# A change to a kernel

A Trainium2 kernel in raw Bass. Each change is traced through the code before it is run; then its result is given, and at the end why.

## The inputs

From the reference program:

~~~python
kernel_name = 'mk_adj_preln_d4_adj_r2_dc1f47'
~~~

The reference program's inputs, by name, type and shape:

~~~text
x: float32 [16, 512, 256]
adj: float32 [16, 512, 512]
L0_gnn_W1: float32 [512, 256]
L0_gnn_b1: float32 [512]
L0_gnn_gamma: float32 [512]
L0_gnn_beta: float32 [512]
L0_gnn_W2: float32 [256, 512]
L0_gnn_b2: float32 [256]
L1_gnn_Wv: float32 [256, 256]
L1_gnn_bv: float32 [256]
L1_gnn_aw: float32 [512, 1]
L1_gnn_ab: float32 [1]
L1_gnn_Wk: float32 [3, 256, 256]
L1_gnn_bk: float32 [3, 256]
L2_gnn_Wp: float32 [8, 256, 32]
L2_gnn_bp: float32 [8, 32]
L2_gnn_C: float32 [8, 32, 32]
L3_gnn_kernel: float32 [256, 256]
~~~

## The kernel

This version passes the check below. Parts that the changes do not touch are left out, as marked.

~~~python
from contextlib import ExitStack
import concourse.bass as bass
from concourse import mybir
F32 = mybir.dt.float32
F32R = mybir.dt.float32r
ALU = mybir.AluOpType
ACT = mybir.ActivationFunctionType
P = 128
EPS = 1e-5
SLOPE = 0.2
class Signal:
    def __init__(self, sem, per, step=1):
        self.sem, self.per, self.step = sem, per, step
    def after(self, b, k, ago=0):
        return b * (self.per * self.step) + (k - ago * self.per) * self.step
class Chain(Signal):
    def begin(self):
        self.n = 0
# ... lines 19 to 23 left out
def seen(b, ago):
    return not (isinstance(b, int) and b < ago)
def graph_layers(nc, x, adj, adjT, W1T, b1, gamma, beta, W2T, b2, WvT, bv, aw, ab, Wk, bk, Wp, bp, CT, K3, out):
    G, N, D = x.shape
# ... lines 28 to 30 left out
    HEADS = 2 * 4
    KH = D // HEADS
    UNITS = 2 * NT
    assert NT == 4 and DT == 2 and KH == 32 and DH == 512
    with ExitStack() as ctx:
        def sb(name, shape, dt=F32):
            return ctx.enter_context(nc.sbuf_tensor(name, shape, dt))
        def sem(name):
            return ctx.enter_context(nc.semaphore(name))
        x_in = sb("x_in", [P, NT, D])
        xf = sb("xf", [P, NT, D])
        adj_n = sb("adj_n", [P, NT, N])
        rows = sb("rows", [P, NT, N])
        wrow = sb("wrow", [P, N])
        inc_n = sb("inc_n", [P, NT, N], F32R)
        inc_t = sb("inc_t", [P, NT, N], F32R)
        hf = sb("hf", [P, NT, D])
        m1 = sb("m1", [P, 2, NT, D], F32R)
        m2 = sb("m2", [P, 2, NT * D], F32R)
        uz = sb("uz", [P, 2, 2 * N], F32R)
        at = sb("at", [P, NT, N])
        xb = sb("xb", [P, NT, D])
        hb = sb("hb", [P, NT, D])
        xp_n = sb("xp_n", [P, NT, D])
        xp_s = sb("xp_s", [P, 2, 2 * N], F32R)
        xc_s = sb("xc_s", [P, 2, 2 * N], F32R)
# ... lines 57 to 62 stand in the diff
        wk = sb("wk", [P, 2, DT, 2 * D], F32R)
        wq = sb("wq", [P, 2, DT, D + 2], F32R)
        v1 = sb("v1", [P, 2, DT, P], F32R)
# ... lines 66 to 85 left out
        bns_f = sb("bns_f", [P, NT, 6])
        mean_f = sb("mean_f", [P, 3, NT])
        tmp_f = sb("tmp_f", [P, 2, NT])
        var_f = sb("var_f", [P, 3, NT])
        rstd_f = sb("rstd_f", [P, 3, NT])
        bns_b = sb("bns_b", [P, NT, 6])
        mean_b = sb("mean_b", [P, 2, NT])
        tmp_b = sb("tmp_b", [P, 2, NT])
        var_b = sb("var_b", [P, 2, NT])
        rstd_b = sb("rstd_b", [P, 2, NT])
        msum = sb("msum", [P, NT])
        mask = sb("mask", [P, NT])
        ring_f = [ctx.enter_context(nc.psum_tensor(f"ring_f{i}", [P, N], F32)) for i in range(3)]
        ring_b = [ctx.enter_context(nc.psum_tensor(f"ring_b{i}", [P, 2, N], F32)) for i in range(2)]
        pv_acc = ctx.enter_context(nc.psum_tensor("pv_acc", [P, N], F32))
        T_M, T_U, T_CONV, T_ZT, T_XW, T_M2, T_Y, T_HT, T_SJ, T_Q, T_TT, T_R, T_X2 = (
            0, 2, 4, 8, 12, 14, 16, 18, 20, 21, 25, 29, 31)
        FRONT_TILES = 33
        H_M, H_U, H_ZT, H_XW, H_M2, H_HT, H_Q, H_TT, H_R = 0, 2, 4, 8, 10, 12, 14, 18, 22
        B_HT, B_XP, B_XC, B_XN, B_S, B_OT, B_TT, B_O = 0, 1, 2, 3, 4, 20, 21, 22
        BACK_TILES = 23
        def drained_at(tile):
            return tile + 1 if tile < T_SJ else tile
        def back_drained_at(tile):
            return {B_HT: 1, B_XC: 2, B_OT: 19, B_TT: 20}.get(tile, tile - B_S + 3)
        x_loaded = Signal(sem("x_loaded"), 1, 16)
        adj_loaded = Signal(sem("adj_loaded"), 1, 16)
        adjt_loaded = Signal(sem("adjt_loaded"), 1, 16)
        wrow_loaded = Signal(sem("wrow_loaded"), 1, 16)
        at_loaded = Signal(sem("at_loaded"), 1, 16)
        stk_p_loaded = Signal(sem("stk_p_loaded"), 16, 16)
        stk_c_loaded = Signal(sem("stk_c_loaded"), 16, 16)
        stored = Signal(sem("stored"), 1, 16)
        inc_made = Signal(sem("inc_made"), 2)
        var_made = Signal(sem("var_made"), 3)
        normed = Signal(sem("normed"), 2)
        h_hi_made = Signal(sem("h_hi_made"), 1)
        z_made = Signal(sem("z_made"), NT)
        si_made = Signal(sem("si_made"), NT)
        leaky_made = Signal(sem("leaky_made"), NT)
        trans_made = Signal(sem("trans_made"), NT)
# ... lines 127 to 132 stand in the diff
        dve_f = Chain(sem("dve_f"), 17)
        dve_b = Chain(sem("dve_b"), 6)
        h_made = Signal(sem("h_made"), 2)
# ... lines 136 to 141 left out
        hi_b_made = Signal(sem("hi_b_made"), 3)
        copied_b = Signal(sem("copied_b"), 3)
        tanh_made = Signal(sem("tanh_made"), 2 * UNITS)
        xh_copied = Signal(sem("xh_copied"), 2)
        rstd_made = Signal(sem("rstd_made"), 3)
        h_lo_made = Signal(sem("h_lo_made"), 1)
        xh_sum = Signal(sem("xh_sum"), 2)
        rstd_b_made = Signal(sem("rstd_b_made"), 2)
        xp_lo_made = Signal(sem("xp_lo_made"), 1)
        y_made = Signal(sem("y_made"), 1)
        full = Signal(sem("full"), FRONT_TILES)
        full_b = Signal(sem("full_b"), BACK_TILES)
        pv_made = Signal(sem("pv_made"), UNITS)
        par_loaded = sem("par_loaded")
        const_made = sem("const_made")
        set_dve = sem("set_dve")
        set_pe = sem("set_pe")
        PARAM_LOADS = 20
# ... lines 160 to 211 stand in the diff
            def load_x(b):
                sp.dma_start(x_in[:], nat(x[b])).then_inc(x_loaded.sem, 16)
            def load_adj(b):
                sp.dma_start(adj_n[:], nat(adj[b])).then_inc(adj_loaded.sem, 16)
            def load_wrow(b):
                sp.dma_start(wrow[:], adj[b][0:1, :].broadcast_to([P, N])).then_inc(wrow_loaded.sem, 16)
            def load_adjt(b):
                sp.dma_start(rows[:], nat(adjT[b])).then_inc(adjt_loaded.sem, 16)
            def load_at(b):
                sp.dma_start(at[:], nat(adjT[b])).then_inc(at_loaded.sem, 16)
# ... lines 222 to 230 left out
            with nc.allow_non_contiguous_dma(reason="parameter vectors as columns, once"):
# ... lines 232 to 244 left out
                    (ct[:], CT.rearrange("t p n -> p t n")),
                    (xh_t[0:64, 0, 0:256], bk[0:1, :].broadcast_to([64, D])),
                    (xh_t[0:64, 0, 256:512], bk[1:2, :].broadcast_to([64, D])),
# ... lines 248 to 308 stand in the diff
            pool.memset(ident[:], 0.0).then_inc(const_made, 1)
            pool.memset(mhalf[:], -0.5).then_inc(const_made, 1)
            pool.wait_ge(const_made, 2)
# ... lines 312 to 350 stand in the diff
                act.wait_ge(full.sem, full.after(b, tile + 1))
                src = ring_f[tile % 3]
                if scale is None:
                    act.activation(dst, src[:], ACT.Copy).then_inc(hi_made.sem, 1)
            def hi_scaled(b, k, tile, dst_tile, dst_of):
                act.wait_ge(full.sem, full.after(b, tile + 1))
                for i in range(2):
                    t = 2 * k + i
# ... lines 359 to 371 stand in the diff
            def f_conv1(b):
                for i in range(NT):
                    act.wait_ge(drained.sem, drained.after(b, drained_at(T_CONV + i)))
                    act.activation(rows[:, i], rows[:, i], ACT.Relu).then_inc(relu_made.sem, 1)
            def f_zT(b):
                for k in range(HT_):
                    hi(b, H_ZT + k, T_ZT + k, uz[:].rearrange("p a n -> p (a n)")[:, k * N:(k + 1) * N])
            def f_xw(b):
                for k in range(2):
                    hi(b, H_XW + k, T_XW + k, m1[:, 0, 2 * k:2 * k + 2].rearrange("p t d -> p (t d)"))
            def f_m2(b):
                for k in range(2):
                    hi_scaled(b, k, T_M2 + k, None, lambda t: m2[:, 0, t * D:(t + 1) * D])
            def f_hT(b):
                for c in range(2):
                    hi(b, H_HT + c, T_HT + c, uz[:, 0, c * N:(c + 1) * N])
            def f_q(b):
                act.wait_ge(full.sem, full.after(b, T_SJ + 1))
                act.activation(wrow[:], ring_f[T_SJ % 3][:], ACT.Copy).then_inc(sj_copied.sem, 1)
                for i in range(NT):
                    tile = T_Q + i
                    act.wait_ge(full.sem, full.after(b, tile + 1))
                    act.activation(m1[:, 0, i], ring_f[tile % 3][:, 0:D], ACT.Copy).then_inc(hi_made.sem, 1)
            def f_alpha(b):
                act.wait_ge(sj_copied.sem, sj_copied.after(b, 1))
                for i in range(NT):
                    act.wait_ge(si_made.sem, si_made.after(b, i + 1))
                    act.activation(rows[:, i], wrow[:], ACT.Identity, bias=si[:, i:i + 1], scale=1.0)\
                       .then_inc(e_made.sem, 1)
                for i in range(NT):
                    act.wait_ge(leaky_made.sem, leaky_made.after(b, i + 1))
                    act.activation(rows[:, i], rows[:, i], ACT.Exp).then_inc(exp_made.sem, 1)
            def f_tt(b):
                for j in range(NT):
                    hi(b, H_TT + j, T_TT + j, inc_n[:, j])
            def f_r(b):
                for k in range(2):
                    hi(b, H_R + k, T_R + k, m2[:, 0, k * 2 * D:(k + 1) * 2 * D])
            pair = lambda tile: ring_b[tile % 2]
            def k_norm2(b):
                act.wait_ge(normed_b.sem, normed_b.after(b, 1, ago=1))
                act.activation(hb[:], hb[:], ACT.Relu).then_inc(h_b_made.sem, 1)
            def k_hT(b):
                act.wait_ge(full_b.sem, full_b.after(b, B_HT + 1, ago=1))
                act.activation(stk_c[:, 0:2], pair(B_HT)[:], ACT.Copy).then_inc(hi_b_made.sem, 1)
            def k_xp(b):
                act.wait_ge(full_b.sem, full_b.after(b, B_XP + 1, ago=1))
# ... lines 419 to 422 left out
            def k_xc(b):
# ... lines 424 to 432 left out
            def k_unit(b, u):
                for half in range(2):
                    act.wait_ge(drained_b.sem, drained_b.after(b, back_drained_at(B_S + 2 * u + half), ago=1))
                    v = att[:, u % 2, 2 * half:2 * half + 2]
                    act.activation(v, v, ACT.Tanh).then_inc(tanh_made.sem, 1)
                if u == 4:
                    xh_copy(b, 0)
            def k_outT(b):
                xh_copy(b, 1)
            def k_norm3(b):
                act.wait_ge(normed_b.sem, normed_b.after(b, 2, ago=1))
                for i in range(NT):
                    ins = act.activation(hb[:, i], hb[:, i], ACT.Relu, accum_out=msum[:, i:i + 1])
                ins.then_inc(h_b_made.sem, 1)
            def k_ax(b):
                act.wait_ge(full_b.sem, full_b.after(b, B_TT + 1, ago=1))
                act.activation(stk_c[:, 0:2], pair(B_TT)[:], ACT.Copy).then_inc(hi_b_made.sem, 1)
            def k_out(b):
# ... lines 451 to 468 stand in the diff
            def step(ins, now=False):
                n_set[0] += 1
                ins.then_inc(set_dve, 1)
                if now:
                    dve.wait_ge(set_dve, n_set[0])
            stage, stage2 = att[:].rearrange("p a h n -> p (a h n)"), hb[:].rearrange("p t d -> p (t d)")
            ones, aw1_bc, bet_bc = xp_n[:, 0, 0:P], xp_n[:, 0, P:2 * P], xp_n[:, 1]
            step(dve.memset(ones, 1.0), now=True)
# ... lines 477 to 523 left out
            def stats(chain, b, ago, src, width, bns, mean, var, tmp, ready, given=None):
                if given is None:
                    for i in range(NT):
                        given = dve.bn_stats(bns[:, i], src[:, i])
                chain.link(given)
                here(chain, b, ago)
                dve.tensor_tensor(mean, bns[:, :, 1], bns[:, :, 4], ALU.add)
                dve.tensor_tensor(tmp[:, 0], bns[:, :, 1], bns[:, :, 4], ALU.subtract)
                chain.link(dve.tensor_tensor(tmp[:, 1], bns[:, :, 2], bns[:, :, 5], ALU.add))
                here(chain, b, ago)
                dve.tensor_scalar(mean, mean, 0.5, None, ALU.mult)
                dve.tensor_tensor(tmp[:, 0], tmp[:, 0], tmp[:, 0], ALU.mult)
                chain.link(dve.tensor_scalar(tmp[:, 1], tmp[:, 1], 1.0 / width, EPS, ALU.mult, ALU.add))
                here(chain, b, ago)
                dve.scalar_tensor_tensor(var, tmp[:, 0], 0.25, tmp[:, 1], ALU.mult, ALU.add)\
                   .then_inc(ready.sem, 1)
            def lo(b, k, tile, dst, hi_part):
                dve.wait_ge(hi_made.sem, hi_made.after(b, k + 1))
                dve.tensor_tensor(dst, ring_f[tile % 3][:], hi_part.bitcast(F32), ALU.subtract)\
                   .then_inc(drained.sem, 1)
            def lo_scaled(b, k, h, tile, dst_of, hi_of):
                dve.wait_ge(hi_made.sem, hi_made.after(b, h + 1))
                for i in range(2):
                    t = 2 * k + i
# ... lines 548 to 566 stand in the diff
                dve_f.link(dve.reciprocal(be[:], cnt[:]))
            def f_dn(b):
                dve.wait_ge(wrow_loaded.sem, wrow_loaded.after(b, 1))
                for i in range(NT):
                    ins = dve.scalar_tensor_tensor(rows[:, i], adj_n[:, i], 0.0, wrow[:], ALU.not_equal, ALU.mult,
                                                   accum_out=dsum[:, i:i + 1])
                dve_f.link(ins)
                here(dve_f, b)
                dve_f.link(dve.tensor_scalar(dmax[:], dsum[:], 1e-37, None, ALU.max))
                here(dve_f, b)
# ... lines 577 to 599 stand in the diff
                def node_stats(i):
                    dve.wait_ge(relu_made.sem, relu_made.after(b, i + 1))
                    return dve.bn_stats(bns_f[:, i], rows[:, i])
                for i in range(NT):
                    tile = T_CONV + i
                    dve.wait_ge(full.sem, full.after(b, tile + 1))
                    dve.scalar_tensor_tensor(rows[:, i], ring_f[tile % 3][:], dn[:, i:i + 1], b1_bc[:], ALU.mult,
                                             ALU.add).then_inc(drained.sem, 1)
# ... lines 608 to 610 left out
            def f_zT(b):
                dve.wait_ge(rstd_made.sem, rstd_made.after(b, 2))
                for i in range(NT):
                    dve.tensor_scalar(rows[:, i], rows[:, i], mean_f[:, 1, i:i + 1], rstd_f[:, 1, i:i + 1],
                                      ALU.subtract, ALU.mult).then_inc(z_made.sem, 1)
# ... lines 616 to 618 left out
            def f_xw(b):
# ... lines 620 to 622 left out
            def f_m2(b):
# ... lines 624 to 638 left out
            def f_norm1(b):
                dve.wait_ge(rstd_made.sem, rstd_made.after(b, 3))
                for i in range(NT):
                    ins = dve.tensor_scalar(hf[:, i], xf[:, i], mean_f[:, 2, i:i + 1], rstd_f[:, 2, i:i + 1],
                                            ALU.subtract, ALU.mult)
                ins.then_inc(normed.sem, 1)
            def f_hT(b):
                for c in range(2):
                    lo(b, H_HT + c, T_HT + c, uz[:, 1, c * N:(c + 1) * N], uz[:, 0, c * N:(c + 1) * N])
            def f_q(b):
                for i in range(NT):
                    tile = T_Q + i
                    dve.wait_ge(hi_made.sem, hi_made.after(b, H_Q + i + 1))
                    dve.tensor_scalar(si[:, i:i + 1], ring_f[tile % 3][:, D:D + 1], cst, None, ALU.add)\
# ... lines 653 to 663 stand in the diff
                                                   accum_out=rs[:, i:i + 1])
                dve_f.link(ins)
                here(dve_f, b)
# ... lines 667 to 672 stand in the diff
                       .then_inc(trans_made.sem, 1)
                dve_f.end()
            def f_tt(b):
                for j in range(NT):
                    lo(b, H_TT + j, T_TT + j, inc_t[:, j], inc_n[:, j])
            def f_r(b):
                for k in range(2):
# ... lines 680 to 708 stand in the diff
                   .then_inc(drained_b.sem, 1)
            def k_xp(b):
                if seen(b, 2):
                    dve.wait_ge(stk_p_loaded.sem, stk_p_loaded.after(b, 16, ago=2))
                dve.wait_ge(copied_b.sem, copied_b.after(b, 1, ago=1))
                dve.tensor_copy(xp_s[:, 0], att[:, 0, 0:2].rearrange("p t n -> p (t n)")).then_inc(xp_hi_made.sem, 1)
            def k_xc(b):
                dve.wait_ge(hi_b_made.sem, hi_b_made.after(b, 2, ago=1))
                dve.tensor_tensor(xc_s[:, 1], pair(B_XC)[:].rearrange("p t n -> p (t n)"), xc_s[:, 0].bitcast(F32),
                                  ALU.subtract).then_inc(drained_b.sem, 1)
            def k_unit(b, u):
                t = u % NT
                if u == 0:
# ... lines 722 to 727 stand in the diff
                    tile = B_S + 2 * u + half
                    dve.wait_ge(full_b.sem, full_b.after(b, tile + 1, ago=1))
                    dve.tensor_tensor(att[:, u % 2, 2 * half:2 * half + 2], pair(tile)[:],
# ... lines 731 to 736 stand in the diff
                    ins = dve.scalar_tensor_tensor(v, pair(B_OT)[:, g].rearrange("p (t d) -> p t d", t=NT), 0.0, v,
                                                   ALU.max, ALU.add)
                ins.then_inc(drained_b.sem, 1)
                dve.wait_ge(drained_b.sem, drained_b.after(b, back_drained_at(B_OT), ago=1))
# ... lines 741 to 761 stand in the diff
                for n, (lhsT, rhs) in enumerate(pairs):
                    ins = pe.matmul(dst, lhsT, rhs, start=(n == 0), stop=(n == len(pairs) - 1),
                                    skip_group_check=True)
                return ins
            def three(lh, ll, rh, rl):
                return [(lh, rh), (lh, rl), (ll, rh)]
            stage, stage2 = att[:].rearrange("p a h n -> p (a h n)"), hb[:].rearrange("p t d -> p (t d)")
# ... lines 769 to 780 left out
            products(ring_b[0][:, 0, 0:2], [(ones, bva)]).then_inc(set_pe, 1)
            pe.wait_ge(set_dve, SET_DONE)
            def bank(b, tile):
# ... lines 784 to 790 left out
                return ring_f[tile % 3]
            def bank_b(b, tile):
                before, ago = (tile - 2, 1) if tile >= 2 else ({0: B_O, 1: B_TT}[tile], 2)
                if before in (B_XP, B_XN, B_O):
                    if seen(b, ago):
                        pe.wait_ge(copied_b.sem, copied_b.after(b, {B_XP: 1, B_XN: 2, B_O: 3}[before], ago=ago))
                else:
                    if seen(b, ago):
# ... lines 799 to 819 stand in the diff
                for i in range(NT):
                    ps = bank(b, T_CONV + i)
# ... lines 822 to 825 left out
                    products(ps[:], pairs).then_inc(full.sem, 1)
            def f_zT(b):
                pe.wait_ge(z_made.sem, z_made.after(b, NT))
                for k in range(HT_):
                    ps = bank(b, T_ZT + k)
                    for i in range(NT):
                        ins = pe.transpose(ps[:, i * P:(i + 1) * P], rows[:, i, k * P:(k + 1) * P], ident[:])
                    ins.then_inc(full.sem, 1)
            def f_xw(b):
                pe.wait_ge(drained.sem, drained.after(b, drained_at(T_ZT + 3)))
                zh, zl = (a[:].rearrange("p a n -> p (a n)") for a in (uz, m2))
                for q in range(2):
                    ps = bank(b, T_XW + q)
# ... lines 839 to 955 left out
            def k_unit(b, u):
                g, t = divmod(u, NT)
                if u == 0:
                    pe.wait_ge(stk_p_loaded.sem, stk_p_loaded.after(b, 16, ago=1))
                    pe.wait_ge(stk_c_loaded.sem, stk_c_loaded.after(b, 16, ago=1))
                for half in range(2):
                    ps = bank_b(b, B_S + 2 * u + half)
                    for k in range(2):
                        h = 4 * g + 2 * half + k
                        ins = products(ps[:, k], [(stk_p[:, h, t * P:(t + 1) * P], stk_c[:, h])])
                    ins.then_inc(full_b.sem, 1)
                if u:
                    attend(b, u - 1)
            def k_outT(b):
                attend(b, UNITS - 1)
                ps = bank_b(b, B_OT)
# ... lines 972 to 975 left out
                ins.then_inc(full_b.sem, 1)
            def k_ax(b):
                pe.wait_ge(h_b_made.sem, h_b_made.after(b, 2, ago=1))
                ps = bank_b(b, B_TT)
                for c in range(DT):
                    ins = products(ps[:, c], [(hb[:, t, c * P:(c + 1) * P], at[:, t]) for t in range(NT)])
                ins.then_inc(full_b.sem, 1)
            def k_out(b):
                pe.wait_ge(drained_b.sem, drained_b.after(b, back_drained_at(B_TT), ago=1))
                ps = bank_b(b, B_O)
                for i in range(NT):
                    pairs = []
                    for c in range(DT):
                        v = slice(i * P, (i + 1) * P)
# ... lines 990 to 1002 stand in the diff
    from concourse.bass_utils import run_bass_kernel_spmd
    a = {k: np.asarray(v) for k, v in inputs.items()}
# ... lines 1005 to 1030 left out
~~~

## The check

Each version is built for the chip and then run in the instruction-level simulator with its race detector on. The run must end, and the outputs must be finite and agree with the reference within bounds. A version can fail by a data race, a semaphore race, a deadlock, NaN or inf, wrong values, a read of memory that it has not written, or a refusal by the build. The simulator fills memory that was never written with NaN and refuses most reads of bytes that still belong to an earlier tile.

## Change 1, to the kernel above

~~~diff
--- before.py
+++ after.py
@@ -57,6 +57,7 @@
         stk_p = sb("stk_p", [P, HEADS, N], F32R)
         stk_c = sb("stk_c", [P, HEADS, N], F32R)
         att = sb("att", [P, 2, 4, N])
+        y_part = att[:, 1, 0:2].rearrange("p t (u d) -> p (t u) d", d=D)
         xh_t = sb("xh_t", [P, 2, N])
         w1 = sb("w1", [P, 2, DT, DH], F32R)
         w2 = sb("w2", [P, 2, HT_, D], F32R)
@@ -127,6 +128,7 @@
         drained = Signal(sem("drained"), FRONT_TILES - 1)
         var_b_made = Signal(sem("var_b_made"), 2)
         normed_b = Signal(sem("normed_b"), 2)
+        x_kept = Signal(sem("x_kept"), 1)
         xp_hi_made = Signal(sem("xp_hi_made"), 1)
         mask_made = Signal(sem("mask_made"), 1)
         drained_b = Signal(sem("drained_b"), 20)
@@ -160,52 +162,14 @@
         SET_DONE = 50
         BE_LINK = 5
         block = ctx.enter_context(nc.Block())
-        def run_steps(front, back):
-            f = front if front else (lambda step: None)
-            k = back if back else (lambda step: None)
-            f("prep")
-            k("stats2")
-            f("norm0")
-            k("norm2")
-            k("hT")
-            f("m")
-            k("xp")
-            f("u")
-            k("xc")
-            f("conv1")
-            k("unit0")
-            f("zT")
-            k("unit1")
-            f("xw")
-            k("unit2")
-            f("m2")
-            k("unit3")
-            f("y")
-            k("unit4")
-            f("norm1")
-            k("unit5")
-            f("hT")
-            f("q")
-            k("unit6")
-            f("alpha")
-            k("unit7")
-            f("tt")
-            k("outT")
-            f("r")
-            k("norm3")
-            k("ax")
-            k("out")
-            f("x2")
-        def program(engine, front_steps, back_steps):
-            def front(b):
-                return lambda step: front_steps[step](b) if step in front_steps else None
-            def back(b):
-                return lambda step: back_steps[step](b) if step in back_steps else None
-            run_steps(front(0), None)
-            run_steps(front(1), back(1))
-            with engine.Fori(2, G) as b:
-                run_steps(front(b), back(b))
-            run_steps(None, back(G))
+        def all_turns(engine, turn):
+            turn(-1, front=False, back=False)
+            turn(0, back=False)
+            turn(1)
+            with engine.Fori(2, G - 1) as b:
+                turn(b)
+            turn(G - 1, ahead=False)
+            turn(G, front=False, ahead=False)
         @block.sync
         def _(sp):
             nat = lambda a: a.rearrange("(t p) n -> p t n", p=P)
@@ -248,61 +212,46 @@
                 ):
                     sp.dma_start(dst, src).then_inc(par_loaded, 16)
                 sp.dma_start(xh_t[0:64, 1, 0:256], bk[2:3, :].broadcast_to([64, D])).then_inc(par_loaded, 16)
-            def prefetch(b):
-                def x_next():
+            def stack(b, dst, src, part, group, loaded):
+                for h in range(4):
+                    sp.dma_start(
+                        dst[32 * group:32 * group + 32, h:HEADS:4, :].bitcast(F32),
+                        src[32 * h:32 * h + 32, part, :].rearrange("p (t n) -> p t n", t=2).bitcast(F32),
+                    ).then_inc(loaded.sem, 16)
+            def stacks(b):
+                if seen(b, 2):
+                    sp.wait_ge(full_b.sem, full_b.after(b, B_S + 2 * UNITS, ago=2))
+                sp.wait_ge(xp_hi_made.sem, xp_hi_made.after(b, 1, ago=1))
+                stack(b, stk_p, xp_s, 0, 0, stk_p_loaded)
+                stack(b, stk_p, xp_s, 0, 2, stk_p_loaded)
+                sp.wait_ge(xp_lo_made.sem, xp_lo_made.after(b, 1, ago=1))
+                stack(b, stk_p, xp_s, 1, 1, stk_p_loaded)
+                stack(b, stk_p, xp_s, 1, 3, stk_p_loaded)
+                sp.wait_ge(hi_b_made.sem, hi_b_made.after(b, 2, ago=1))
+                stack(b, stk_c, xc_s, 0, 0, stk_c_loaded)
+                stack(b, stk_c, xc_s, 0, 1, stk_c_loaded)
+                sp.wait_ge(drained_b.sem, drained_b.after(b, back_drained_at(B_XC), ago=1))
+                stack(b, stk_c, xc_s, 1, 2, stk_c_loaded)
+                stack(b, stk_c, xc_s, 1, 3, stk_c_loaded)
+            def turn(b, front=True, back=True, ahead=True):
+                if back:
+                    stacks(b)
+                if front and ahead:
                     sp.wait_ge(xh_sum.sem, xh_sum.after(b, 1))
                     load_x(b + 1)
-                def wrow_adj_next():
                     sp.wait_ge(leaky_made.sem, leaky_made.after(b, NT))
                     load_wrow(b + 1)
                     sp.wait_ge(trans_made.sem, trans_made.after(b, NT))
                     load_adj(b + 1)
-                def adjt_next():
                     sp.wait_ge(full.sem, full.after(b, T_TT + NT))
                     load_adjt(b + 1)
-                return {"conv1": x_next, "tt": wrow_adj_next, "r": adjt_next}
-            def stacks(b):
-                def place(dst, src, part, group, sig):
-                    for h in range(4):
-                        sp.dma_start(
-                            dst[32 * group:32 * group + 32, h:HEADS:4, :].bitcast(F32),
-                            src[32 * h:32 * h + 32, part, :].rearrange("p (t n) -> p t n", t=2).bitcast(F32),
-                        ).then_inc(sig.sem, 16)
-                if seen(b, 2):
-                    sp.wait_ge(full_b.sem, full_b.after(b, B_S + 2 * UNITS, ago=2))
-                sp.wait_ge(xp_hi_made.sem, xp_hi_made.after(b, 1, ago=1))
-                place(stk_p, xp_s, 0, 0, stk_p_loaded)
-                place(stk_p, xp_s, 0, 2, stk_p_loaded)
-                sp.wait_ge(xp_lo_made.sem, xp_lo_made.after(b, 1, ago=1))
-                place(stk_p, xp_s, 1, 1, stk_p_loaded)
-                place(stk_p, xp_s, 1, 3, stk_p_loaded)
-                sp.wait_ge(hi_b_made.sem, hi_b_made.after(b, 2, ago=1))
-                place(stk_c, xc_s, 0, 0, stk_c_loaded)
-                place(stk_c, xc_s, 0, 1, stk_c_loaded)
-                sp.wait_ge(drained_b.sem, drained_b.after(b, back_drained_at(B_XC), ago=1))
-                place(stk_c, xc_s, 1, 2, stk_c_loaded)
-                place(stk_c, xc_s, 1, 3, stk_c_loaded)
-            def store(b):
-                sp.wait_ge(full_b.sem, full_b.after(b, B_TT + 1, ago=1))
-                if not (isinstance(b, int) and b == G):
-                    load_at(b)
-                sp.wait_ge(y_made.sem, y_made.after(b, 1, ago=1))
-                sp.dma_start(nat(out[b - 1]), hb[:]).then_inc(stored.sem, 16)
-            def turn(b, has_front=True, has_back=True, has_next=True):
-                nxt = prefetch(b) if has_next else {}
-                if has_back:
-                    stacks(b)
-                for step in ("conv1", "tt", "r"):
-                    if step in nxt:
-                        nxt[step]()
-                if has_back:
-                    store(b)
-            turn(0, has_back=False)
-            turn(1)
-            with sp.Fori(2, G - 1) as b:
-                turn(b)
-            turn(G - 1, has_next=False)
-            turn(G, has_next=False)
+                if back:
+                    if front:
+                        sp.wait_ge(full_b.sem, full_b.after(b, B_TT + 1, ago=1))
+                        load_at(b)
+                    sp.wait_ge(y_made.sem, y_made.after(b, 1, ago=1))
+                    sp.dma_start(nat(out[b - 1]), xb[:]).then_inc(stored.sem, 16)
+            all_turns(sp, turn)
             sp.wait_ge(stored.sem, 16 * G)
         @block.gpsimd
         def _(pool):
@@ -312,39 +261,48 @@
             pool.affine_select(out=ident[:], in_=ident[:], compare_op=ALU.not_equal, fill=1.0, base=0,
                                pattern=[[-1, P]], channel_multiplier=1).then_inc(const_made, 1)
             pool.wait_ge(par_loaded, 16 * PARAM_LOADS)
-            def rstd(b, k):
-                pool.wait_ge(var_made.sem, var_made.after(b, k + 1))
+            def rstd(b, k, ago=0):
+                pool.wait_ge(var_made.sem, var_made.after(b, k + 1, ago))
                 pool.tensor_tensor(rstd_f[:, k], var_f[:, k], mhalf[:], ALU.pow).then_inc(rstd_made.sem, 1)
             def rstd_back(b, k):
                 pool.wait_ge(var_b_made.sem, var_b_made.after(b, k + 1, ago=1))
                 pool.tensor_tensor(rstd_b[:, k], var_b[:, k], mhalf[:], ALU.pow).then_inc(rstd_b_made.sem, 1)
-            def f_norm0(b):
-                rstd(b, 0)
-            def f_m(b):
-                pool.wait_ge(h_hi_made.sem, h_hi_made.after(b, 1))
-                pool.tensor_tensor(m2[:, 1], hf[:].rearrange("p t d -> p (t d)"), m2[:, 0].bitcast(F32),
-                                   ALU.subtract).then_inc(h_lo_made.sem, 1)
+            def a_norm0(b):
+                rstd(b, 0, ago=-1)
+            def a_h0(b):
+                pool.wait_ge(h_hi_made.sem, h_hi_made.after(b, 1, ago=-1))
+                pool.tensor_tensor(m1[:, 1], hf[:], m1[:, 0].bitcast(F32), ALU.subtract)\
+                    .then_inc(h_lo_made.sem, 1)
+            def f_sum(b):
+                if seen(b, 1):
+                    pool.wait_ge(x_kept.sem, x_kept.after(b, 1, ago=1))
                 pool.tensor_tensor(xf[:], x_in[:], hf[:], ALU.add).then_inc(xh_sum.sem, 1)
                 pool.wait_ge(xh_sum.sem, xh_sum.after(b, 1))
                 pool.tensor_tensor(xf[:], xf[:], b2_bc[:].unsqueeze(1).broadcast_to([P, NT, D]),
                                    ALU.add).then_inc(xh_sum.sem, 1)
+            def f_rstd1(b):
+                rstd(b, 1)
+            def f_rstd2(b):
+                rstd(b, 2)
+            def k_rstd2(b):
+                rstd_back(b, 0)
+            def k_rstd3(b):
+                rstd_back(b, 1)
             def k_xp(b):
                 pool.wait_ge(xp_hi_made.sem, xp_hi_made.after(b, 1, ago=1))
                 pool.tensor_tensor(xp_s[:, 1], att[:, 0, 0:2].rearrange("p t n -> p (t n)"),
                                    xp_s[:, 0].bitcast(F32), ALU.subtract).then_inc(xp_lo_made.sem, 1)
-            def k_out(b):
+            def k_y(b):
                 pool.wait_ge(copied_b.sem, copied_b.after(b, 3, ago=1))
-                pool.tensor_tensor(hb[:], hb[:], xb[:], ALU.add).then_inc(y_made.sem, 1)
-            program(pool, {
-                "norm0": f_norm0, "m": f_m,
-                "zT": lambda b: rstd(b, 1),
-                "norm1": lambda b: rstd(b, 2),
-            }, {
-                "norm2": lambda b: rstd_back(b, 0),
-                "xp": k_xp,
-                "norm3": lambda b: rstd_back(b, 1),
-                "out": k_out,
-            })
+                pool.tensor_tensor(xb[:], y_part, xb[:], ALU.add).then_inc(y_made.sem, 1)
+            def turn(b, front=True, back=True, ahead=True):
+                for present, step in (
+                    (back, k_rstd2), (front, f_sum), (back, k_xp), (front, f_rstd1), (front, f_rstd2),
+                    (ahead, a_norm0), (back, k_rstd3), (ahead, a_h0), (back, k_y),
+                ):
+                    if present:
+                        step(b)
+            all_turns(pool, turn)
         @block.scalar
         def _(act):
             def hi(b, k, tile, dst, scale=None, half=None):
@@ -359,13 +317,13 @@
                     ins = act.activation(dst_of(t), ring_f[tile % 3][:, i * D:(i + 1) * D], ACT.Copy,
                                          scale=be[:, t:t + 1])
                 ins.then_inc(hi_made.sem, 1)
-            def relu_h(b, k):
-                act.wait_ge(normed.sem, normed.after(b, k + 1))
+            def relu_h(b, k, ago=0):
+                act.wait_ge(normed.sem, normed.after(b, k + 1, ago))
                 act.activation(hf[:], hf[:], ACT.Relu).then_inc(h_made.sem, 1)
             def f_m(b):
                 act.wait_ge(dve_f.sem, dve_f.after(b, BE_LINK))
                 for k in range(2):
-                    hi_scaled(b, k, T_M + k, None, lambda t: m1[:, 0, t])
+                    hi_scaled(b, k, T_M + k, None, lambda t: m2[:, 0, t * D:(t + 1) * D])
             def f_u(b):
                 for c in range(2):
                     hi(b, H_U + c, T_U + c, uz[:, 0, c * N:(c + 1) * N])
@@ -451,18 +409,27 @@
                 act.wait_ge(full_b.sem, full_b.after(b, B_O + 1, ago=1))
                 act.wait_ge(mask_made.sem, mask_made.after(b, 1, ago=1))
                 for i in range(NT):
-                    ins = act.activation(hb[:, i], pair(B_O)[:, i // 2, (i % 2) * D:(i % 2) * D + D], ACT.Relu,
+                    ins = act.activation(y_part[:, i], pair(B_O)[:, i // 2, (i % 2) * D:(i % 2) * D + D], ACT.Relu,
                                          scale=mask[:, i:i + 1])
                 ins.then_inc(copied_b.sem, 1)
             act.wait_ge(set_dve, SET_DONE)
-            program(act, {
-                "norm0": lambda b: relu_h(b, 0), "m": f_m, "u": f_u, "conv1": f_conv1, "zT": f_zT, "xw": f_xw,
-                "m2": f_m2, "norm1": lambda b: relu_h(b, 1), "hT": f_hT, "q": f_q, "alpha": f_alpha, "tt": f_tt,
-                "r": f_r,
-            }, {
-                "norm2": k_norm2, "hT": k_hT, "xp": k_xp, "xc": k_xc, "outT": k_outT, "norm3": k_norm3, "ax": k_ax,
-                "out": k_out, **{f"unit{u}": (lambda b, u=u: k_unit(b, u)) for u in range(UNITS)},
-            })
+            def a_h0(b):
+                relu_h(b, 0, ago=-1)
+            def f_norm1(b):
+                relu_h(b, 1)
+            def unit(u):
+                return lambda b: k_unit(b, u)
+            def turn(b, front=True, back=True, ahead=True):
+                for present, step in (
+                    (front, f_m), (back, k_norm2), (back, k_hT), (front, f_u), (back, k_xp), (front, f_conv1),
+                    (back, k_xc), (front, f_zT), (back, unit(0)), (front, f_xw), (back, unit(1)), (front, f_m2),
+                    (back, unit(2)), (back, unit(3)), (front, f_norm1), (back, unit(4)), (front, f_hT), (front, f_q),
+                    (back, unit(5)), (front, f_alpha), (back, unit(6)), (back, unit(7)), (front, f_tt),
+                    (back, k_outT), (ahead, a_h0), (back, k_norm3), (front, f_r), (back, k_ax), (back, k_out),
+                ):
+                    if present:
+                        step(b)
+            all_turns(act, turn)
         @block.vector
         def _(dve):
             n_set = [0]
@@ -548,19 +515,17 @@
                     ins = dve.scalar_tensor_tensor(dst_of(t), ring_f[tile % 3][:, i * D:(i + 1) * D], be[:, t:t + 1],
                                                    hi_of(t).bitcast(F32), ALU.mult, ALU.subtract)
                 ins.then_inc(drained.sem, 1)
-            def f_prep(b):
-                dve_f.begin()
-                dve.wait_ge(x_loaded.sem, x_loaded.after(b, 1))
-                stats(dve_f, b, 0, x_in, D, bns_f, mean_f[:, 0], var_f[:, 0], tmp_f, var_made)
-                dve.wait_ge(adjt_loaded.sem, adjt_loaded.after(b, 1))
+            def f_H(b):
+                dve.wait_ge(adj_loaded.sem, adj_loaded.after(b, 1))
                 if seen(b, 1):
                     dve.wait_ge(full.sem, full.after(b, FRONT_TILES, ago=1))
+                dve.tensor_scalar(inc_n[:], adj_n[:], 0.0, None, ALU.not_equal).then_inc(inc_made.sem, 1)
+            def f_HT(b):
+                dve.wait_ge(adjt_loaded.sem, adjt_loaded.after(b, 1))
                 for j in range(NT):
                     ins = dve.tensor_scalar(inc_t[:, j], rows[:, j], 0.0, None, ALU.not_equal, ALU.add,
                                             accum_out=cnt[:, j:j + 1])
                 ins.then_inc(inc_made.sem, 1)
-                dve.wait_ge(adj_loaded.sem, adj_loaded.after(b, 1))
-                dve.tensor_scalar(inc_n[:], adj_n[:], 0.0, None, ALU.not_equal).then_inc(inc_made.sem, 1)
                 dve.wait_ge(inc_made.sem, inc_made.after(b, 2))
                 dve_f.link(dve.tensor_scalar(cnt[:], cnt[:], 1.0, None, ALU.max))
                 here(dve_f, b)
@@ -577,23 +542,26 @@
                 dve_f.link(dve.reciprocal(dmax[:], dmax[:]))
                 here(dve_f, b)
                 dve.scalar_tensor_tensor(dn[:], dsum[:], 0.0, dmax[:], ALU.is_gt, ALU.mult)
-            def norm(b, k):
-                dve.wait_ge(rstd_made.sem, rstd_made.after(b, k + 1))
-            def f_norm0(b):
-                dve.wait_ge(rstd_made.sem, rstd_made.after(b, 1))
+            def a_stats0(b):
+                dve_f.begin()
+                dve.wait_ge(x_loaded.sem, x_loaded.after(b, 1, ago=-1))
+                stats(dve_f, b, -1, x_in, D, bns_f, mean_f[:, 0], var_f[:, 0], tmp_f, var_made)
+            def a_norm0(b):
+                dve.wait_ge(rstd_made.sem, rstd_made.after(b, 1, ago=-1))
                 for i in range(NT):
                     ins = dve.tensor_scalar(hf[:, i], x_in[:, i], mean_f[:, 0, i:i + 1], rstd_f[:, 0, i:i + 1],
                                             ALU.subtract, ALU.mult)
                 ins.then_inc(normed.sem, 1)
-                f_dn(b)
+            def a_h0(b):
+                dve.wait_ge(h_made.sem, h_made.after(b, 1, ago=-1))
+                if seen(b, 0):
+                    dve.wait_ge(full.sem, full.after(b, T_R + 2))
+                dve.tensor_copy(m1[:, 0], hf[:]).then_inc(h_hi_made.sem, 1)
             def f_m(b):
-                dve.wait_ge(h_made.sem, h_made.after(b, 1))
-                dve.tensor_copy(m2[:, 0], hf[:].rearrange("p t d -> p (t d)")).then_inc(h_hi_made.sem, 1)
-            def f_m_lo(b):
-                for k in range(2):
-                    lo_scaled(b, k, H_M + k, T_M + k, lambda t: m1[:, 1, t], lambda t: m1[:, 0, t])
+                for k in range(2):
+                    lo_scaled(b, k, H_M + k, T_M + k, lambda t: m2[:, 1, t * D:(t + 1) * D],
+                              lambda t: m2[:, 0, t * D:(t + 1) * D])
             def f_u(b):
-                f_m_lo(b)
                 for c in range(2):
                     lo(b, H_U + c, T_U + c, uz[:, 1, c * N:(c + 1) * N], uz[:, 0, c * N:(c + 1) * N])
             def f_conv1(b):
@@ -653,11 +621,12 @@
                        .then_inc(si_made.sem, 1)
                     dve.tensor_tensor(m1[:, 1, i], ring_f[tile % 3][:, 0:D], m1[:, 0, i].bitcast(F32), ALU.subtract)\
                        .then_inc(drained.sem, 1)
-            def f_alpha(b):
+            def f_leaky(b):
                 for i in range(NT):
                     dve.wait_ge(e_made.sem, e_made.after(b, i + 1))
                     dve.scalar_tensor_tensor(rows[:, i], rows[:, i], SLOPE, rows[:, i], ALU.mult, ALU.max)\
                        .then_inc(leaky_made.sem, 1)
+            def f_alpha(b):
                 for i in range(NT):
                     dve.wait_ge(exp_made.sem, exp_made.after(b, i + 1))
                     ins = dve.scalar_tensor_tensor(rows[:, i], adj_n[:, i], 1.0, rows[:, i], ALU.mult, ALU.mult,
@@ -667,6 +636,7 @@
                 dve_f.link(dve.tensor_scalar(rs[:], rs[:], 1e-12, None, ALU.add))
                 here(dve_f, b)
                 dve_f.link(dve.reciprocal(rs[:], rs[:]))
+            def f_trans(b):
                 here(dve_f, b)
                 for i in range(NT):
                     dve.tensor_scalar(rows[:, i], rows[:, i], rs[:, i:i + 1], None, ALU.mult)\
@@ -680,29 +650,29 @@
                     v = slice(k * 2 * D, (k + 1) * 2 * D)
                     lo(b, H_R + k, T_R + k, m2[:, 1, v], m2[:, 0, v])
             def f_x2(b):
-                if seen(b, 1):
-                    dve.wait_ge(y_made.sem, y_made.after(b, 1, ago=1))
                 for k in range(2):
                     tile = T_X2 + k
                     dve.wait_ge(full.sem, full.after(b, tile + 1))
                     v = slice(2 * k, 2 * k + 2)
-                    dve.scalar_tensor_tensor(xb[:, v], ring_f[tile % 3][:].rearrange("p (t d) -> p t d", t=2), 0.0,
+                    dve.scalar_tensor_tensor(xf[:, v], ring_f[tile % 3][:].rearrange("p (t d) -> p t d", t=2), 0.0,
                                              xf[:, v], ALU.max, ALU.add).then_inc(drained.sem, 1)
             pair = lambda tile: ring_b[tile % 2]
             def k_stats2(b):
                 dve_b.begin()
                 dve.wait_ge(drained.sem, drained.after(b, drained_at(T_X2 + 1), ago=1))
-                stats(dve_b, b, 1, xb, D, bns_b, mean_b[:, 0], var_b[:, 0], tmp_b, var_b_made)
-            def norm_back(b, k):
+                stats(dve_b, b, 1, xf, D, bns_b, mean_b[:, 0], var_b[:, 0], tmp_b, var_b_made)
+            def norm_back(b, k, src):
                 dve.wait_ge(rstd_b_made.sem, rstd_b_made.after(b, k + 1, ago=1))
                 for i in range(NT):
-                    ins = dve.tensor_scalar(hb[:, i], xb[:, i], mean_b[:, k, i:i + 1], rstd_b[:, k, i:i + 1],
+                    ins = dve.tensor_scalar(hb[:, i], src[:, i], mean_b[:, k, i:i + 1], rstd_b[:, k, i:i + 1],
                                             ALU.subtract, ALU.mult)
                 ins.then_inc(normed_b.sem, 1)
             def k_norm2(b):
+                norm_back(b, 0, xf)
+            def k_keep(b):
                 if seen(b, 2):
                     dve.wait_ge(stored.sem, stored.after(b, 1, ago=2))
-                norm_back(b, 0)
+                dve.tensor_copy(xb[:], xf[:]).then_inc(x_kept.sem, 1)
             def k_hT(b):
                 dve.wait_ge(hi_b_made.sem, hi_b_made.after(b, 1, ago=1))
                 dve.tensor_tensor(stk_c[:, 2:4], pair(B_HT)[:], stk_c[:, 0:2].bitcast(F32), ALU.subtract)\
@@ -722,6 +692,8 @@
                     dve.wait_ge(at_loaded.sem, at_loaded.after(b, 1, ago=1))
                     dve.wait_ge(xp_lo_made.sem, xp_lo_made.after(b, 1, ago=1))
                     dve.wait_ge(full_b.sem, full_b.after(b, B_XN + 1, ago=1))
+                if u == 1 and seen(b, 2):
+                    dve.wait_ge(y_made.sem, y_made.after(b, 1, ago=2))
                 if u >= 2:
                     dve.wait_ge(pv_made.sem, pv_made.after(b, u - 1, ago=1))
                 for half in range(2):
@@ -731,6 +703,7 @@
                                       at[:, t].unsqueeze(1).broadcast_to([P, 2, N]), ALU.mult)\
                        .then_inc(drained_b.sem, 1)
             def k_outT(b):
+                dve.wait_ge(x_kept.sem, x_kept.after(b, 1, ago=1))
                 dve.wait_ge(full_b.sem, full_b.after(b, B_OT + 1, ago=1))
                 for g in range(2):
                     v = xb[:, :, g * P:(g + 1) * P]
@@ -741,21 +714,29 @@
                 stats(dve_b, b, 1, xb, D, bns_b, mean_b[:, 1], var_b[:, 1], tmp_b, var_b_made)
                 dve_b.end()
             def k_norm3(b):
-                norm_back(b, 1)
-            def k_ax(b):
+                norm_back(b, 1, xb)
+            def k_mask(b):
                 dve.wait_ge(h_b_made.sem, h_b_made.after(b, 2, ago=1))
                 dve.tensor_scalar(mask[:], msum[:], 0.0, None, ALU.is_gt).then_inc(mask_made.sem, 1)
+            def k_ax(b):
                 dve.wait_ge(hi_b_made.sem, hi_b_made.after(b, 3, ago=1))
                 dve.tensor_tensor(stk_c[:, 2:4], pair(B_TT)[:], stk_c[:, 0:2].bitcast(F32), ALU.subtract)\
                    .then_inc(drained_b.sem, 1)
-            program(dve, {
-                "prep": f_prep, "norm0": f_norm0, "m": f_m, "u": f_u, "conv1": f_conv1, "zT": f_zT, "xw": f_xw,
-                "m2": f_m2, "y": f_y, "norm1": f_norm1, "hT": f_hT, "q": f_q, "alpha": f_alpha, "tt": f_tt, "r": f_r,
-                "x2": f_x2,
-            }, {
-                "stats2": k_stats2, "norm2": k_norm2, "hT": k_hT, "xp": k_xp, "xc": k_xc, "outT": k_outT,
-                "norm3": k_norm3, "ax": k_ax, **{f"unit{u}": (lambda b, u=u: k_unit(b, u)) for u in range(UNITS)},
-            })
+            def unit(u):
+                return lambda b: k_unit(b, u)
+            def turn(b, front=True, back=True, ahead=True):
+                for present, step in (
+                    (front, f_H), (front, f_HT), (back, k_stats2), (front, f_m), (back, k_norm2), (back, k_keep),
+                    (front, f_dn), (back, k_hT), (front, f_u), (back, k_xp), (front, f_conv1), (back, k_xc),
+                    (front, f_zT), (back, unit(0)), (front, f_xw), (back, unit(1)), (front, f_m2), (back, unit(2)),
+                    (front, f_y), (back, unit(3)), (front, f_norm1), (back, unit(4)), (front, f_hT), (front, f_q),
+                    (front, f_leaky), (back, unit(5)), (front, f_alpha), (back, unit(6)), (front, f_trans),
+                    (back, unit(7)), (front, f_tt), (ahead, a_stats0), (back, k_outT), (ahead, a_norm0),
+                    (back, k_norm3), (back, k_mask), (front, f_r), (ahead, a_h0), (back, k_ax), (front, f_x2),
+                ):
+                    if present:
+                        step(b)
+            all_turns(dve, turn)
         @block.tensor
         def _(pe):
             def products(dst, pairs):
@@ -799,21 +780,22 @@
                         pe.wait_ge(drained_b.sem, drained_b.after(b, back_drained_at(before), ago=ago))
                 return ring_b[tile % 2]
             def f_m(b):
-                pe.wait_ge(inc_made.sem, inc_made.after(b, 2))
+                pe.wait_ge(inc_made.sem, inc_made.after(b, 1))
                 pe.wait_ge(h_hi_made.sem, h_hi_made.after(b, 1))
                 pe.wait_ge(h_lo_made.sem, h_lo_made.after(b, 1))
                 for k in range(2):
                     ps = bank(b, T_M + k)
                     for e in (2 * k, 2 * k + 1):
                         ins = products(ps[:, (e % 2) * D:(e % 2 + 1) * D],
-                                       [(inc_n[:, i, e * P:(e + 1) * P], m2[:, part, i * D:(i + 1) * D])
+                                       [(inc_n[:, i, e * P:(e + 1) * P], m1[:, part, i])
                                         for i in range(NT) for part in (0, 1)])
                     ins.then_inc(full.sem, 1)
             def f_u(b):
+                pe.wait_ge(inc_made.sem, inc_made.after(b, 2))
                 pe.wait_ge(drained.sem, drained.after(b, drained_at(T_M + 1)))
                 for c in range(2):
                     ps = bank(b, T_U + c)
-                    products(ps[:], [(m1[:, part, j, c * P:(c + 1) * P], inc_t[:, j])
+                    products(ps[:], [(m2[:, part, j * D + c * P:j * D + (c + 1) * P], inc_t[:, j])
                                      for j in range(NT) for part in (0, 1)]).then_inc(full.sem, 1)
             def f_conv1(b):
                 pe.wait_ge(drained.sem, drained.after(b, drained_at(T_U + 1)))
@@ -990,13 +972,19 @@
                         pairs += three(stk_c[:, c, v], stk_c[:, 2 + c, v], k3[:, 0, c], k3[:, 1, c])
                     ins = products(ps[:, i // 2, (i % 2) * D:(i % 2 + 1) * D], pairs)
                 ins.then_inc(full_b.sem, 1)
-            program(pe, {
-                "m": f_m, "u": f_u, "conv1": f_conv1, "zT": f_zT, "xw": f_xw, "m2": f_m2, "y": f_y, "hT": f_hT,
-                "q": f_q, "tt": f_tt, "r": f_r, "x2": f_x2,
-            }, {
-                "hT": k_hT, "xp": k_xp, "xc": k_xc, "outT": k_outT, "ax": k_ax, "out": k_out,
-                **{f"unit{u}": (lambda b, u=u: k_unit(b, u)) for u in range(UNITS)},
-            })
+            def unit(u):
+                return lambda b: k_unit(b, u)
+            def turn(b, front=True, back=True, ahead=True):
+                for present, step in (
+                    (front, f_m), (back, k_hT), (front, f_u), (back, k_xp), (front, f_conv1), (back, k_xc),
+                    (front, f_zT), (back, unit(0)), (front, f_xw), (back, unit(1)), (front, f_m2), (back, unit(2)),
+                    (front, f_y), (back, unit(3)), (back, unit(4)), (front, f_hT), (front, f_q), (back, unit(5)),
+                    (back, unit(6)), (back, unit(7)), (front, f_tt), (back, k_outT), (front, f_r), (back, k_ax),
+                    (front, f_x2), (back, k_out),
+                ):
+                    if present:
+                        step(b)
+            all_turns(pe, turn)
 def kernel(**inputs):
     import numpy as np
     import concourse.bacc as bacc
~~~

### Trace

1. Hunks in order.
   - `y_part` views att[:, 1, 0:2] as [P, 4, 256]. `x_kept` is a new semaphore with per 1.
   - `run_steps` and `program` become `all_turns`, with one ordered list per compute engine and a turn(-1).
   - SP: same loads and stacks; the store now sends xb.
   - Pool: `rstd` takes `ago`. `a_norm0` and `a_h0` run a turn early, `f_sum` waits x_kept, and `k_y` writes xb.
   - ACT: `f_m` writes m2 instead of m1, `k_out` writes `y_part`, and there is a new order list.
   - DVE: `f_prep` splits into `f_H`, `f_HT` and `a_stats0`; `a_h0` writes m1; `k_keep` copies xf to xb; `f_x2` works in xf; unit 1 waits y_made; `f_alpha` splits into `f_leaky`, `f_alpha` and `f_trans`; new order list.
   - PE: `f_m` reads m1, `f_u` reads m2, the inc_made waits are split, and there is a new order list.

2. Shifted counts. `a_stats0` waits `x_loaded.after(b, 1, ago=-1)` = 16b + 32. At b=-1 that is 16 (the first load), and at b=0 it is 32. `var_made.after(b, 1, ago=-1)` = 3b + 4, which is 1 at b=-1 and 4 at b=0, after three increments of graph 0. `normed` and `h_made` give 2b + 3 (1, then 3), and `h_hi_made` gives b + 2, which PE in the next turn awaits as b + 1. All agree.

3. The chain dve_f (17 per turn). `a_stats0` begins it with 3 links, the max in `f_HT` is 4, and `reciprocal(be)` is 5, matching BE_LINK = 5. `f_dn` adds 3 (8), the two stats calls in conv1 and y add 6 (14, their call lines being left out), and `f_alpha` adds 3 (17). `dve_f.end()` closes in `f_trans`, before the next `a_stats0` begins. With ago=-1 `here` waits 17(b+1) + n. This closes.

4. Does xf get overwritten while the back half reads it? Pool `f_sum(b)` waits `x_kept.after(b, 1, ago=1)` = b for b ≥ 1. The b-th increment is `k_keep` of turn b, behind `k_stats2` and `k_norm2` on DVE. In turn 1 the wait is 1. The reads of the old xf are ordered.

5. Does xb change during its store? `k_keep` waits `stored.after(b, 1, ago=2)` = 16(b-1), the store of turn b-1. Pool `k_y` writes xb after copied_b 3. ACT's `k_out` raises that after mask_made, which DVE raises after `k_norm3` has read xb. This holds.

6. `y_part` lies in att[:, 1]. ACT writes it after full_b B_O, long after PE's attend of unit 7. The next DVE write into att[:, 1] is unit 1, under `dve.wait_ge(y_made.sem, y_made.after(b, 1, ago=2))` = b - 1, the Pool add of the previous turn. This holds for turn 2 (value 1) as well.

7. m1 and m2 swap roles. `a_h0` writes m1 after `full.after(b, T_R + 2)` = 33b + 31. Whether PE's `f_x2` also reads m1 is in left-out lines. ACT's `f_m` writes m2 after link 5, which follows DVE's wait for `FRONT_TILES` of the turn before. DVE's zT lo part overwrites m2 only after hi_made of ZT, hence after PE's `f_u`. Nothing fails in the printed lines.

8. Next, the order lists against each other. Since `f_alpha` on DVE was cut in two, the part of each list around it needs walking.
   - DVE: `(front, f_hT), (front, f_q), (front, f_leaky), (back, unit(5)), (front, f_alpha), (back, unit(6))`.
   - ACT: `(front, f_hT), (front, f_q), (back, unit(5)), (front, f_alpha), (back, unit(6)), (back, unit(7))`.
   - PE: `(front, f_q), (back, unit(5)), (back, unit(6)), (back, unit(7)), (front, f_tt)`.

   Does ACT reach its `f_alpha` before DVE needs it? DVE's `f_leaky` opens with `dve.wait_ge(e_made.sem, e_made.after(b, i + 1))`. The printed increments of e_made are in ACT's `f_alpha`, on the `ACT.Identity` activation. ACT places unit(5) ahead of that function.

9. What does ACT's unit(5) need? `act.wait_ge(drained_b.sem, drained_b.after(b, back_drained_at(B_S + 2 * u + half), ago=1))`. For u = 5 and half = 0 the tile is 4 + 10 = 14, and `back_drained_at(14)` = 14 - 4 + 3 = 13. In turn 1 the value is 20 + (13 - 20) = 13.

   DVE's increments of drained_b in that turn are: HT makes 1, XC makes 2, and units 0 to 4 make ten, for 12. The thirteenth is the mask multiply of DVE's own unit(5), half 0, which stands after `f_leaky`. So ACT cannot pass at 12.

10. Could e_made already be high enough? Turn 0 has no back steps, so ACT goes straight from `f_q` to `f_alpha` and raises e_made four times. DVE's leaky passes there. In turn 1 `e_made.after(1, 1)` is per + 1. The declaration is left out, but four increments per graph and the waits up to `i + 1` = NT imply a per of 4, so the wait is 5. After turn 0 the count is 4, and the fifth comes from ACT's `f_alpha` in turn 1, behind unit(5). The wait is not met.

11. Is there any escape? Each engine's program waits in order. PE can fill the unit 5 tile, but filling raises full_b, not drained_b. Pool raises neither semaphore. Turn 1 has both front and back present in `turn(1)`, so both lists apply. The cycle is DVE `f_leaky` → ACT `f_alpha` → ACT unit(5) → DVE unit(5) → DVE `f_leaky`, with no timing that breaks it. The run stops in turn 1.

12. Remaining places. Around the turn's end, DVE's `a_stats0`, `k_outT`, `a_norm0`, `k_norm3` face Pool's `a_norm0`, `k_rstd3`, `a_h0` and ACT's `a_h0`, `k_norm3`, `f_r`; each wait there looks backward. SP's load of x comes before its later waits, so `a_stats0` is fed. The removed `y_made` wait in `f_x2` guarded xb, which that step no longer writes.

13. Weighing. The renamed buffers and early counts hold in the printed lines; whether PE's `f_x2` reads m1 is an open point, and no printed line shows a race. The crossing of `f_leaky` with unit(5) is certain on every schedule and bites in turn 1, before any output is stored. The forecast is a hang.

Verdict before the run: it deadlocks (chance of passing: 3 in 100).

### Result

The version deadlocked.

~~~text
DeadlockException: Deadlock detected!
simulate(): machine quiescent with 50 timeline(s) still parked — deadlock:
  core 0 I-124: parked on SemWait { wait: SyncWait { sync_type: semaphore, id: 114, ant_name: Some("leaky_made"), wait_mode: sem_ge_imm, wait_value: Some(8), wait_reg: None }, receive_overhead_ns: 0 }
  core 0 I-1615: parked on SemWait { wait: SyncWait { sync_type: semaphore, id: 129, ant_name: Some("e_made"), wait_mode: sem_ge_imm, wait_value: Some(5), wait_reg: None }, receive_overhead_ns: 7 }
  core 0 I-3450: parked on SemWait { wait: SyncWait { sync_type: semaphore, id: 122, ant_name: Some("drained_b"), wait_mode: sem_ge_imm, wait_value: Some(13), wait_reg: None }, receive_overhead_ns: 29 }
[cut]
~~~

## Trying a fix

Steps 8 to 11 found it. e_made 5 is DVE's `f_leaky`, drained_b 13 PE's unit(6) (ACT's unit(5) waits for the same value), leaky_made 8 SP's trailing wait; the rest is cut. ACT's `f_alpha` must precede its unit(5); moving it there keeps DVE's split, with unit(5) between leaky and the masking.

~~~diff
--- before.py
+++ after.py
@@ -425,5 +425,5 @@
                     (back, k_xc), (front, f_zT), (back, unit(0)), (front, f_xw), (back, unit(1)), (front, f_m2),
                     (back, unit(2)), (back, unit(3)), (front, f_norm1), (back, unit(4)), (front, f_hT), (front, f_q),
-                    (back, unit(5)), (front, f_alpha), (back, unit(6)), (back, unit(7)), (front, f_tt),
+                    (front, f_alpha), (back, unit(5)), (back, unit(6)), (back, unit(7)), (front, f_tt),
                     (back, k_outT), (ahead, a_h0), (back, k_norm3), (front, f_r), (back, k_ax), (back, k_out),
                 ):
~~~

ACT's `f_alpha` then needs only si_made and leaky_made, which DVE raises before its unit(5). DVE's unit(5) needs pv_made 4 of its graph, whose tanh ACT has finished in unit(3); ACT's unit(5) follows, and unit(6) meets the same order on both. No count or buffer changes. The printed lists around the turn's end also walk through. The remaining risk is a race in left-out lines, such as PE's `f_x2`, that the deadlock hid. Chance of passing: 88 in 100.

The patched version passed the check.

The patched version passed the simulator check (it was not run on a chip), so the moved step cures the deadlock. The forecast's "needs only" is false: `f_alpha` also waits sj_copied, raised in ACT's `f_q`. "Must precede" is too strong: DVE's `f_leaky` could go behind its unit(5) instead. The tanh claim guesses at left-out `attend`. ACT's unit(5) now stands behind all four Exp.

## Why change 1 failed

Each engine's steps wait in the order of its list, and a cycle of such waits has no way out; the rule comes from the code. Before the change, `run_steps` gave the four compute engines one common order (SP had its own `turn`), with `f("alpha")` between unit6 and unit7. A chip would hang too (not run); the Trainium skill's page "Debugging Trainium Hangs" counts unsatisfiable semaphore waits among the usual causes.

The trace in hindsight. The forecast of the trace was right. Steps 8 to 11 decided it, and their numbers agree with the message and with a recount. Step 8 is false in "was cut in two": DVE's `f_alpha` became three functions, as step 1 says; the lists quoted there are right.

Step 12's "each wait there looks backward" holds of earlier steps, not of earlier turns: ACT's `k_norm3` waits for a normed_b increment that DVE makes in the same turn, and Pool's `a_norm0` likewise waits for DVE's `a_stats0` of the same turn and feeds DVE's `a_norm0`. They close by list order.

Step 10 inferred the per of e_made, whose declaration is left out; the printed 5 settles it. Steps 3 and 7 rested partly on left-out lines (the stats calls, PE's `f_x2`). The deadlock does not settle those, but the patched version keeps them and passed in the simulator.

To carry over. When per-engine step lists are reordered, or a function is split on one engine only, walk the lists against each other: for each wait, find the increment and check that nothing before it on the incrementing engine waits, directly or through other engines, for what the waiting engine does only after that wait.
